# Attention-score stage of layer 0: index staging for the source-row gathers moved from Pool copies to SP-queue DMAs, mask scratch shared with `alpha`, larger dynamic DMA scratch

A Trainium2 kernel in raw Bass, reviewed for correctness before it was run.

## The reference

~~~python
import numpy as np
import jax
import jax.numpy as jnp
def _softmax(x, axis=-1):
    return jax.nn.softmax(x, axis=axis)
def _gelu(x):
    return jax.nn.gelu(x, approximate=True)
def _silu(x):
    return jax.nn.silu(x)
def _sigmoid(x):
    return jax.nn.sigmoid(x)
def _layernorm(x, axis=-1, eps=1e-05):
    m = jnp.mean(x, axis=axis, keepdims=True)
    v = jnp.var(x, axis=axis, keepdims=True)
    return (x - m) / jnp.sqrt(v + eps)
def _scatter_add(tgt, idx, src, axis=0):
    return tgt.at[idx].add(src)
def _segment_sum(src, seg, n):
    return jax.ops.segment_sum(src, seg, n)
kernel_name = 'mk_gnn_preln_d4_gnn_r8_c35749'
def setup_inputs(seed: int=0):
    np.random.seed(seed)
    _w = jnp.asarray
    def _rec_inputs():
        import jax
        import jax.numpy as jnp
        _gk = jax.random.key(seed)
        x = -0.0009044 + 1 * jax.random.normal(jax.random.fold_in(_gk, 1), (12500, 32), jnp.float32)
        src = jax.random.randint(jax.random.fold_in(_gk, 2), (200000,), 0, 12500, jnp.int32)
        dst = jax.random.randint(jax.random.fold_in(_gk, 3), (200000,), 0, 12500, jnp.int32)
        _o = jnp.argsort(dst, stable=True)
        src = src[_o]
        dst = dst[_o]
        edge_attr3_2x32 = -8.16379e-05 + 0.999858 * jax.random.normal(jax.random.fold_in(_gk, 12), (200000, 2, 32), jnp.float32)
        edge_attr_4 = 0.00086875 + 0.999764 * jax.random.normal(jax.random.fold_in(_gk, 13), (200000, 4), jnp.float32)
        edge_attr_8 = jax.random.uniform(jax.random.fold_in(_gk, 14), (200000, 8), jnp.float32, 0.0, 1)
        return (x, src, dst, edge_attr3_2x32, edge_attr_4, edge_attr_8)
    x, src, dst, edge_attr3_2x32, edge_attr_4, edge_attr_8 = _rec_inputs()
    def _L0_gnn_setup():
        import jax, jax.numpy as jnp
        import numpy as np
        N = 6250
        E = 200000
        H = 2
        F = 32
        IN = 32
        OUT = 32
        NEG_SLOPE = 0.2
        key = jax.random.key(seed)
        ks = jax.random.split(key, 11)
        s = 0.1
        return {'feat': jax.random.normal(ks[0], (N, IN), jnp.float32), 'r_feat': jax.random.normal(ks[1], (E, H, F), jnp.float32), 'src': jax.random.randint(ks[2], (E,), 0, N), 'dst': jax.random.randint(ks[3], (E,), 0, N), 'W1': jax.random.normal(ks[4], (IN, OUT), jnp.float32) * s, 'b1': jnp.zeros((OUT,), jnp.float32), 'W2s': jax.random.normal(ks[5], (IN, H * F), jnp.float32) * s, 'b2s': jnp.zeros((H * F,), jnp.float32), 'W2d': jax.random.normal(ks[6], (IN, H * F), jnp.float32) * s, 'b2d': jnp.zeros((H * F,), jnp.float32), 'attn': jax.random.normal(ks[7], (1, H, F), jnp.float32) * s}
    _L0_gnn_all = _L0_gnn_setup()
    _L0_gnn_in = {k: v for k, v in _L0_gnn_all.items() if k in ('W1', 'b1', 'W2s', 'b2s', 'W2d', 'b2d', 'attn')}
    del _L0_gnn_all
    def _L1_gnn_setup():
        import jax, jax.numpy as jnp
        import numpy as np
        N_NODES = 6250
        N_EDGES = 200000
        D_FEAT = 32
        key = jax.random.key(seed)
        kx, ke = jax.random.split(key)
        x = jax.random.normal(kx, (N_NODES, D_FEAT), dtype=jnp.float32)
        edge_index = jax.random.randint(ke, (2, N_EDGES), 0, N_NODES, dtype=jnp.int64)
        return {'x': x, 'edge_index': edge_index, 'num_nodes': N_NODES}
    _L1_gnn_all = _L1_gnn_setup()
    _L1_gnn_in = {k: v for k, v in _L1_gnn_all.items() if k in ()}
    del _L1_gnn_all
    def _L2_gnn_setup():
        import jax, jax.numpy as jnp
        import numpy as np
        N = 4096
        E = 65536
        MUL = 8
        NB = 8
        HR = 64
        NTP = 4 * MUL * MUL
        AVG_NEI = 16.0
        INV_SQRT3 = 1.0 / np.sqrt(3.0)
        ALPHA = 1.0 / np.sqrt(2.0 * MUL)
        key = jax.random.key(seed)
        ks = jax.random.split(key, 12)
        h = jax.random.normal(ks[0], (N, 4 * MUL), jnp.float32)
        edge_index = jax.random.randint(ks[1], (2, E), 0, N)
        edge_sh = jax.random.normal(ks[2], (E, 4), jnp.float32)
        edge_radial = jax.random.uniform(ks[3], (E, NB), jnp.float32)
        def lin(k, fi, fo):
            return (jax.random.normal(k, (fi, fo), jnp.float32) / np.sqrt(fi)).astype(jnp.float32)
        W1 = lin(ks[4], NB, HR)
        b1 = jnp.zeros((HR,), jnp.float32)
        W2 = lin(ks[5], HR, HR)
        b2 = jnp.zeros((HR,), jnp.float32)
        W3 = lin(ks[6], HR, NTP)
        b3 = jnp.zeros((NTP,), jnp.float32)
        Ws = jax.random.normal(ks[7], (MUL, MUL), jnp.float32)
        Wv = jax.random.normal(ks[8], (MUL, MUL), jnp.float32)
        return dict(h=h, edge_index=edge_index, edge_sh=edge_sh, edge_radial=edge_radial, n_atoms=N, W1=W1, b1=b1, W2=W2, b2=b2, W3=W3, b3=b3, Ws=Ws, Wv=Wv)
    _L2_gnn_all = _L2_gnn_setup()
    _L2_gnn_in = {k: v for k, v in _L2_gnn_all.items() if k in ('W1', 'b1', 'W2', 'b2', 'W3', 'b3', 'Ws', 'Wv')}
    del _L2_gnn_all
    def _L3_gnn_setup():
        import jax, jax.numpy as jnp
        import numpy as np
        N_NODES = 6250
        DEG = 16
        N_HEAD = 4
        F_IN = 32
        F_OUT = 32
        key = jax.random.key(seed)
        k_h, k_w, k_fw, k_fb = jax.random.split(key, 4)
        h = jax.random.normal(k_h, (N_NODES, F_IN), dtype=jnp.float32)
        src = jnp.repeat(jnp.arange(N_NODES, dtype=jnp.int64), DEG)
        offs = (jnp.arange(DEG, dtype=jnp.int64) + 1) * 97
        dst = (src.reshape(N_NODES, DEG) + offs[None, :]).reshape(-1) % N_NODES
        edge_index = jnp.stack([src, dst], axis=0)
        gain = 1.414
        bound_w = gain * np.sqrt(6.0 / (F_IN + F_OUT))
        w = jax.random.uniform(k_w, (N_HEAD, F_IN, F_OUT), jnp.float32, -bound_w, bound_w)
        bound_fc = np.sqrt(1.0 / (2 * F_OUT))
        fc_w = jax.random.uniform(k_fw, (1, 2 * F_OUT), jnp.float32, -bound_fc, bound_fc)
        fc_b = jax.random.uniform(k_fb, (1,), jnp.float32, -bound_fc, bound_fc)
        bias = jnp.zeros((F_OUT,), jnp.float32)
        return {'h': h, 'edge_index': edge_index, 'w': w, 'fc_w': fc_w, 'fc_b': fc_b, 'bias': bias}
    _L3_gnn_all = _L3_gnn_setup()
    _L3_gnn_in = {k: v for k, v in _L3_gnn_all.items() if k in ('w', 'fc_w', 'fc_b', 'bias')}
    del _L3_gnn_all
    return {'x': x, 'src': src, 'dst': dst, 'edge_attr3_2x32': edge_attr3_2x32, 'edge_attr_4': edge_attr_4, 'edge_attr_8': edge_attr_8, 'L0_gnn_W1': _L0_gnn_in['W1'], 'L0_gnn_b1': _L0_gnn_in['b1'], 'L0_gnn_W2s': _L0_gnn_in['W2s'], 'L0_gnn_b2s': _L0_gnn_in['b2s'], 'L0_gnn_W2d': _L0_gnn_in['W2d'], 'L0_gnn_b2d': _L0_gnn_in['b2d'], 'L0_gnn_attn': _L0_gnn_in['attn'], 'L2_gnn_W1': _L2_gnn_in['W1'], 'L2_gnn_b1': _L2_gnn_in['b1'], 'L2_gnn_W2': _L2_gnn_in['W2'], 'L2_gnn_b2': _L2_gnn_in['b2'], 'L2_gnn_W3': _L2_gnn_in['W3'], 'L2_gnn_b3': _L2_gnn_in['b3'], 'L2_gnn_Ws': _L2_gnn_in['Ws'], 'L2_gnn_Wv': _L2_gnn_in['Wv'], 'L3_gnn_w': _L3_gnn_in['w'], 'L3_gnn_fc_w': _L3_gnn_in['fc_w'], 'L3_gnn_fc_b': _L3_gnn_in['fc_b'], 'L3_gnn_bias': _L3_gnn_in['bias']}
def reference(x, src, dst, edge_attr3_2x32, edge_attr_4, edge_attr_8, L0_gnn_W1, L0_gnn_b1, L0_gnn_W2s, L0_gnn_b2s, L0_gnn_W2d, L0_gnn_b2d, L0_gnn_attn, L2_gnn_W1, L2_gnn_b1, L2_gnn_W2, L2_gnn_b2, L2_gnn_W3, L2_gnn_b3, L2_gnn_Ws, L2_gnn_Wv, L3_gnn_w, L3_gnn_fc_w, L3_gnn_fc_b, L3_gnn_bias):
    import jax
    import jax.numpy as jnp
    def _L0_gnn_ref(feat, r_feat, src, dst, W1, b1, W2s, b2s, W2d, b2d, attn):
        import jax, jax.numpy as jnp
        import numpy as np
        N = 6250
        E = 200000
        H = 2
        F = 32
        IN = 32
        OUT = 32
        NEG_SLOPE = 0.2
        n = feat.shape[0]
        feat_src = (feat @ W2s + b2s).reshape(n, H, F)
        feat_dst = (feat @ W2d + b2d).reshape(n, H, F)
        en = feat_src[src]
        ev = feat_dst[dst]
        e = jax.nn.leaky_relu(en + ev, negative_slope=NEG_SLOPE)
        e = jnp.sum(e * attn, axis=-1, keepdims=True)
        m = jax.ops.segment_max(e, dst, num_segments=n)
        m = jnp.where(jnp.isfinite(m), m, 0.0)
        ee = jnp.exp(e - m[dst])
        denom = jax.ops.segment_sum(ee, dst, num_segments=n)
        alpha = ee / jnp.maximum(denom[dst], 1e-09)
        msg = jax.nn.softmax(en * r_feat * alpha, axis=-1)
        g_agg = jax.ops.segment_sum(msg, dst, num_segments=n)
        g_sum = jnp.sum(g_agg, axis=1)
        rst = (feat + g_sum) @ W1 + b1
        return rst
    def _L1_gnn_ref(x, edge_index, num_nodes):
        import jax, jax.numpy as jnp
        import numpy as np
        N_NODES = 6250
        N_EDGES = 200000
        D_FEAT = 32
        src = edge_index[0]
        dst = edge_index[1]
        msgs = x[src]
        out = jax.ops.segment_sum(msgs, dst, num_segments=num_nodes)
        return out
    def _L2_gnn_ref(h, edge_index, edge_sh, edge_radial, n_atoms, W1, b1, W2, b2, W3, b3, Ws, Wv):
        import jax, jax.numpy as jnp
        import numpy as np
        N = 4096
        E = 65536
        MUL = 8
        NB = 8
        HR = 64
        NTP = 4 * MUL * MUL
        AVG_NEI = 16.0
        INV_SQRT3 = 1.0 / np.sqrt(3.0)
        ALPHA = 1.0 / np.sqrt(2.0 * MUL)
        src, dst = (edge_index[0], edge_index[1])
        x = jax.nn.silu(edge_radial @ W1 + b1)
        x = jax.nn.silu(x @ W2 + b2)
        tpw = x @ W3 + b3
        P = MUL * MUL
        W00 = tpw[:, 0 * P:1 * P].reshape(-1, MUL, MUL)
        W110 = tpw[:, 1 * P:2 * P].reshape(-1, MUL, MUL)
        W01 = tpw[:, 2 * P:3 * P].reshape(-1, MUL, MUL)
        W10 = tpw[:, 3 * P:4 * P].reshape(-1, MUL, MUL)
        hs = h[:, :MUL]
        hv = h[:, MUL:].reshape(-1, MUL, 3)
        hs_e = hs[src]
        hv_e = hv[src]
        sh0 = edge_sh[:, 0]
        sh1 = edge_sh[:, 1:4]
        m0 = ALPHA * (jnp.einsum('eu,euw->ew', hs_e * sh0[:, None], W00) + INV_SQRT3 * jnp.einsum('eui,ei,euw->ew', hv_e, sh1, W110))
        m1 = ALPHA * (jnp.einsum('eu,ei,euw->ewi', hs_e, sh1, W01) + jnp.einsum('eui,euw->ewi', hv_e * sh0[:, None, None], W10))
        messages = jnp.concatenate([m0, m1.reshape(-1, 3 * MUL)], axis=-1)
        agg = jax.ops.segment_sum(messages, dst, num_segments=n_atoms) / np.sqrt(AVG_NEI)
        self0 = hs @ Ws / np.sqrt(MUL)
        self1 = jnp.einsum('nui,uw->nwi', hv, Wv) / np.sqrt(MUL)
        h_self = jnp.concatenate([self0, self1.reshape(-1, 3 * MUL)], axis=-1)
        return h_self + agg
    def _L3_gnn_ref(h, edge_index, w, fc_w, fc_b, bias):
        import jax, jax.numpy as jnp
        import numpy as np
        N_NODES = 6250
        DEG = 16
        N_HEAD = 4
        F_IN = 32
        F_OUT = 32
        n_head, f_in, f_out = w.shape
        n = h.shape[0]
        src, dst = (edge_index[0], edge_index[1])
        hp = jnp.einsum('nf,hfo->hno', h, w)
        w_src = fc_w[0, :f_out]
        w_dst = fc_w[0, f_out:]
        a_src = jnp.einsum('hnf,f->hn', hp, w_src)
        a_dst = jnp.einsum('hnf,f->hn', hp, w_dst)
        e = a_src[:, src] + a_dst[:, dst] + fc_b[0]
        e = jax.nn.leaky_relu(e, negative_slope=0.2)
        seg_max = jax.ops.segment_max(e.T, src, num_segments=n)
        e = jnp.exp(e - seg_max.T[:, src])
        seg_sum = jax.ops.segment_sum(e.T, src, num_segments=n)
        att = e / seg_sum.T[:, src]
        msg = att[:, :, None] * hp[:, dst, :]
        agg = jax.vmap(lambda m: jax.ops.segment_sum(m, src, num_segments=n))(msg)
        out = agg.mean(axis=0) + bias
        return out
    edge_index = jnp.stack([src, dst])
    h = jnp.maximum(_layernorm(x, axis=-1), 0.0)
    x = x + _L0_gnn_ref(h, edge_attr3_2x32, src, dst, L0_gnn_W1, L0_gnn_b1, L0_gnn_W2s, L0_gnn_b2s, L0_gnn_W2d, L0_gnn_b2d, L0_gnn_attn)
    h = jnp.maximum(_layernorm(x, axis=-1), 0.0)
    x = x + _L1_gnn_ref(h, edge_index, 12500)
    h = jnp.maximum(_layernorm(x, axis=-1), 0.0)
    x = x + _L2_gnn_ref(h, edge_index, edge_attr_4, edge_attr_8, 12500, L2_gnn_W1, L2_gnn_b1, L2_gnn_W2, L2_gnn_b2, L2_gnn_W3, L2_gnn_b3, L2_gnn_Ws, L2_gnn_Wv)
    h = jnp.maximum(_layernorm(x, axis=-1), 0.0)
    x = x + _L3_gnn_ref(h, edge_index, L3_gnn_w, L3_gnn_fc_w, L3_gnn_fc_b, L3_gnn_bias)
    return x
_drawn_inputs = setup_inputs
def setup_inputs(seed=0):
    import zlib
    import numpy as np
    out = dict(_drawn_inputs(seed))
    spreads = {'L0_gnn_b1': (0.0, 0.1),
     'L0_gnn_b2s': (0.0, 0.8),
     'L0_gnn_b2d': (0.0, 2.0),
     'L2_gnn_b1': (0.0, 0.8),
     'L2_gnn_b2': (0.0, 2.0),
     'L2_gnn_b3': (0.0, 2.0),
     'L3_gnn_bias': (0.0, 2.0)}
    factors = {'edge_attr3_2x32': 8.0,
     'edge_attr_4': 3.409,
     'edge_attr_8': 8.0,
     'L0_gnn_W2s': 8.0,
     'L0_gnn_W2d': 8.0,
     'L0_gnn_attn': 8.0,
     'L2_gnn_W1': 4.125,
     'L2_gnn_W2': 3.942,
     'L2_gnn_W3': 3.946,
     'L3_gnn_fc_w': 200.0,
     'L2_gnn_Ws': 60.92,
     'L2_gnn_Wv': 30.067,
     'L3_gnn_w': 35.775}
    for name, (base, spread) in spreads.items():
        noise = np.random.default_rng([zlib.crc32(name.encode()), seed]).standard_normal(out[name].shape)
        drawn = base * np.exp(spread * noise) if base else spread * noise
        out[name] = jnp.asarray(drawn.astype(out[name].dtype))
    for name, factor in factors.items():
        out[name] = (out[name] * factor).astype(out[name].dtype)
    return out
~~~

## The kernel before

This version passed the check below.

Parts that the change does not touch are left out, as marked.

~~~python
import concourse.bass as bass
from concourse import mybir
from contextlib import ExitStack
F32 = mybir.dt.float32
I32 = mybir.dt.int32
BF16 = mybir.dt.bfloat16
ALU = mybir.AluOpType
ACT = mybir.ActivationFunctionType
AX = mybir.AxisListType
NODES, REAL_EDGES, FEAT = 12500, 200000, 32
EP = 128
EDGES = EP * 1568
COLS = EDGES // EP
CH = 16
PAIRS = COLS // (2 * CH)
NP = 128
NB = -(-NODES // NP)
TAIL = NODES - (NB - 1) * NP
NPAD = NB * NP
GR = 4
GROUPS = CH // GR
BIG = 1.0e30
HEADS0, HEADS3 = 2, 4
ATT = HEADS3 * FEAT
ATT_SUMS = ATT + HEADS3
ATT_ROW = ATT_SUMS + HEADS3
class Chain:
    def __init__(self, eng, sem):
        self.eng, self.sem, self.n = eng, sem, 0
    def link(self, ins):
# ... lines 31 to 35 left out
    def until(self, n):
        self.eng.wait_ge(self.sem, n)
    def join(self):
        self.eng.wait_ge(self.sem, self.n)
    def step(self, ins):
        self.link(ins)
        self.join()
    def restart(self):
        if self.n:
            self.join()
            self.eng.sem_clear(self.sem)
            self.n = 0
class Kernel:
    def __init__(self, nc, stack):
        self.nc, self.stack, self.sems, self.used, self.owned = nc, stack, {}, [], 0
    def sem(self, name):
        if name not in self.sems:
            self.sems[name] = self.stack.enter_context(self.nc.semaphore(name))
# ... lines 54 to 56 left out
    def own(self, name):
        self.owned += 1
        return self.stack.enter_context(self.nc.semaphore(f"{name}_{self.owned}"))
    def recycle(self):
        names, self.used = self.used, []
        with self.nc.Block() as block:
            @block.sync
            def _(sp):
                for name in names:
                    sp.sem_clear(self.sems[name])
    def wait(self, eng, who, *needs):
        ticking = False
        values = [value if isinstance(value, int) else eng.to_reg(value) for value in needs[1::2]]
        for sem, value in zip(needs[0::2], values):
            if isinstance(value, int):
                if value > 0:
                    eng.wait_ge(sem, value)
            else:
                eng.wait_ge(sem, value)
                ticking = True
        if ticking:
            eng.sem_inc(self.sem("tick_" + who), 1)
def pairs(eng, body, first=0, end=PAIRS, ahead=False):
    if first == 0:
        body(0)
        first = 1
    with eng.Fori(first, end - ahead) as i:
        body(i)
    for i in range(end - ahead, end):
        body(i)
def turns(eng, body, first=0, end=PAIRS):
    if first == 0:
        body(0, 0)
        body(1, 1)
        first = 2
    with eng.Fori(0, (end - first) // 2) as j:
        body(2 * j + first, 0)
        body(2 * j + first + 1, 1)
    if (end - first) % 2:
        body(end - 1, 0)
def known_ge(t, n):
    return isinstance(t, int) and t >= n
def first_chunk(t):
    return isinstance(t, int) and t == 0
def first_pair(t):
    return isinstance(t, int) and t < 2
def cols(t):
    return bass.ds(t * CH, CH)
def cols2(i):
    return bass.ds(i * (2 * CH), 2 * CH)
def build(nc, A, out):
    top = ExitStack()
    with top:
        K = Kernel(nc, top)
        names = {}
        def once(name):
            names[name] = names.get(name, 0) + 1
            return name if names[name] == 1 else f"{name}_{names[name]}"
        def sb(stack, name, shape, dt=F32):
            return stack.enter_context(nc.sbuf_tensor(once(name), shape, dt))
        def ps(stack, name, shape, dt=F32):
            return stack.enter_context(nc.psum_tensor(once(name), shape, dt))
        def dram(name, shape, dt=F32):
            return nc.dram_tensor(name, shape, dt, kind="Internal").ap()
        x = sb(top, "x", [NP, NB, FEAT])
        h = sb(top, "h", [NP, NB, FEAT])
        ident = sb(top, "ident", [128, 128])
        identb = sb(top, "identb", [128, 128], BF16)
        ones = sb(top, "ones", [128, 128])
        before = sb(top, "before", [128, 128])
# ... lines 127 to 130 left out
        zeros = sb(top, "zeros", [EP, 784])
        src_i = sb(top, "src_i", [EP, COLS], I32)
        dst_i = sb(top, "dst_i", [EP, COLS], I32)
        last_dst = sb(top, "last_dst", [NP, NB], I32)
# ... lines 135 to 157 left out
        def node_rows(ap):
            return ap.rearrange("(b l) f -> l b f", l=NP)
        with ExitStack() as st:
            iota_i = sb(st, "iota_i", [128, 128], I32)
            pbase_i = sb(st, "pbase_i", [128, 1], I32)
# ... lines 163 to 168 left out
            def _(sp):
                sp.dma_start(src_i[:, :], edge_rows(A["src"])).then_inc(loaded, 16)
                sp.dma_start(dst_i[:, :], edge_rows(A["dst"])).then_inc(loaded, 16)
                full = (NB - 1) * NP
# ... lines 173 to 175 left out
                sp.wait_ge(loaded, 64)
            @block.gpsimd
            def _(pool):
                c = Chain(pool, chain_p)
                nc.gpsimd.iota(iota_i[:, :], [[1, 128]], base=0, channel_multiplier=0).then_inc(iotas, 1)
                nc.gpsimd.iota(pbase_i[:, :], [[0, 1]], base=0, channel_multiplier=COLS).then_inc(iotas, 1)
                nc.gpsimd.iota(node_i[:, :], [[NP, NB]], base=0, channel_multiplier=1).then_inc(iotas, 1)
                c.link(nc.gpsimd.memset(ident[:, :], 0.0))
                c.step(nc.gpsimd.memset(before[:, :], 0.0))
                nc.gpsimd.affine_select(out=ident[:, :], in_=ident[:, :], compare_op=ALU.not_equal, fill=1.0,
                                        base=0, pattern=[[-1, 128]], channel_multiplier=1).then_inc(made, 1)
                nc.gpsimd.affine_select(out=before[:, :], in_=before[:, :], compare_op=ALU.is_ge, fill=1.0,
                                        base=0, pattern=[[-1, 128]], channel_multiplier=1).then_inc(made, 1)
                c.restart()
            @block.vector
            def _(dve):
                nc.vector.memset(zeros[:, :], 0.0)
                nc.vector.memset(x[:, NB - 1, :], 0.0).then_inc(zeroed, 1)
                nc.vector.memset(zbias[:, :], 0.0)
                nc.vector.memset(ones[:, :], 1.0)
                dve.wait_ge(iotas, 3)
                nc.vector.tensor_copy(node_of[:, :], node_i[:, :])
                nc.vector.tensor_copy(iota_row[:, :], iota_i[:, :])
                nc.vector.tensor_copy(pbase[:, :], pbase_i[:, :])
                dve.wait_ge(made, 2)
                nc.vector.tensor_copy(identb[:, :], ident[:, :])
        K.recycle()
        class EdgeMasks:
            def __init__(self, name, first_keys, last_keys):
                self.first_keys, self.last_keys = first_keys, last_keys
                self.cont = sb(top, "cont_" + name, [EP, COLS])
                self.endrow = sb(top, "endrow_" + name, [EP, 1], I32)
                self.fwd_row = sb(top, "fwd_row_" + name, [128, EP])
                self.fwd_all = sb(top, "fwd_all_" + name, [128, EP])
            def scratch(self, st, ends=None, rows=None):
                self.ends = ends
                self.first_seg = ends.first_seg if ends else sb(st, "first_seg", [EP, COLS])
                self.key = sb(st, "key", [EP, COLS])
                self.nxt_i = sb(st, "nxt_i", [EP, 1], I32)
                self.nxt = sb(st, "nxt", [EP, 1])
                self.prv_i = sb(st, "prv_i", [EP, 1], I32)
                self.prv = sb(st, "prv", [EP, 1])
                self.goes_on = sb(st, "goes_on", [EP, 4])
                self.length = sb(st, "length", [EP, 1])
                self.diag = sb(st, "diag", [EP, 2, EP])
                self.rows = ps(st, "rows", [128, 2, 512]) if rows is None else rows
                self.edge_in, self.filled, self.diags, self.rowed = (K.sem(n) for n in ("edge_in", "edge_filled", "edge_diags", "edge_rowed"))
            def load(self, sp):
                sp.wait_ge(self.filled, 1)
                sp.dma_start(self.nxt_i[0:EP - 1, :], self.first_keys[1:EP, :], allow_slow_non_contiguous=True).then_inc(self.edge_in, 16)
                sp.dma_start(self.prv_i[1:EP, :], self.last_keys[0:EP - 1, :], allow_slow_non_contiguous=True).then_inc(self.edge_in, 16)
            def turn(self, pe):
                pe.wait_ge(self.diags, 2)
                for k in range(2):
                    nc.tensor.matmul(self.rows[:, k, 0:EP], ones[0:EP, :], self.diag[:, k, :], start=True, stop=True).then_inc(self.rowed, 1)
            def make(self, dve, c, key_i):
                cont, key, first_seg, length, rows, ends = self.cont, self.key, self.first_seg, self.length, self.rows, self.ends
                c.step(nc.vector.memset(self.prv_i[:, :], -1))
                nc.vector.memset(self.nxt_i[:, :], -1).then_inc(self.filled, 1)
                c.step(nc.vector.tensor_copy(key[:, :], key_i))
                c.step(nc.vector.tensor_tensor(cont[:, 1:COLS], key[:, 1:COLS], key[:, 0:COLS - 1], ALU.is_equal))
                c.link(nc.vector.memset(first_seg[:, 0:1], 1.0))
                c.link(nc.vector.tensor_tensor_scan(first_seg[:, 1:COLS], cont[:, 1:COLS], cont[:, 1:COLS], 1.0, ALU.mult, ALU.min))
                if ends:
                    c.link(nc.vector.memset(ends.last_seg[:, COLS - 1:COLS], 1.0))
                    c.link(nc.vector.tensor_tensor_scan(ends.last_seg[:, 0:COLS - 1][:, ::-1], cont[:, 1:COLS][:, ::-1], cont[:, 1:COLS][:, ::-1],
                                                        1.0, ALU.mult, ALU.min))
                c.join()
# ... lines 244 to 248 left out
                c.step(nc.vector.tensor_copy(self.nxt[:, :], self.nxt_i[:, :]))
                c.link(nc.vector.tensor_tensor(cont[:, 0:1], key[:, 0:1], self.prv[:, :], ALU.is_equal))
                c.step(nc.vector.tensor_tensor(self.goes_on[:, 0:1], key[:, COLS - 1:COLS], self.nxt[:, :], ALU.is_equal))
                nc.vector.tensor_scalar(self.diag[:, 0, :], ident[0:EP, 0:EP], self.goes_on[:, 0:1], None, ALU.mult).then_inc(self.diags, 1)
                nc.vector.tensor_scalar(self.diag[:, 1, :], ident[0:EP, 0:EP], first_seg[:, COLS - 1:COLS], None, ALU.mult).then_inc(self.diags, 1)
                dve.wait_ge(self.rowed, 2)
                c.step(nc.vector.tensor_copy(self.fwd_row[:, :], rows[:, 0, 0:EP]))
                c.step(nc.vector.tensor_tensor(self.fwd_all[:, :], self.fwd_row[:, :], rows[:, 1, 0:EP], ALU.mult))
                if ends:
                    c.link(nc.vector.memset(ends.bwd_row[:, 0:1], 0.0))
                    c.step(nc.vector.tensor_copy(ends.bwd_row[:, 1:EP], rows[:, 0, 0:EP - 1]))
                    c.step(nc.vector.tensor_tensor(ends.bwd_all[:, :], ends.bwd_row[:, :], rows[:, 1, 0:EP], ALU.mult))
        class SegmentEnds:
            def __init__(self, st):
# ... lines 263 to 269 left out
        SET = 14
        SETS = NB // SET
        sums_in = [K.own(f"sums_in{g}") for g in range(SETS)]
        sum_rounds = []
        def node_stage(begin, finish, n_out=FEAT, operand=None, weights=None, gather=None, normal=None, then=None, stores=None):
# ... lines 275 to 277 left out
            with ExitStack() as st:
# ... lines 279 to 302 left out
                def _(sp):
# ... lines 304 to 309 left out
                    for g, at in enumerate(sets):
                        if stores:
                            sp.wait_ge(done, g + 1)
                            for target, source in stores(at):
                                sp.dma_start(target, source).then_inc(stored, 16)
                                sent += 1
                    if sent:
                        sp.wait_ge(stored, 16 * sent)
                @block.gpsimd
                def _(pool):
# ... lines 320 to 418 left out
        def mend_sums(table, width):
            final = edge_rows(table)[:, COLS - 1, :]
            with ExitStack() as st:
# ... lines 422 to 442 left out
                def _(dve):
# ... lines 444 to 450 left out
                    dve.wait_ge(got, 16)
                    nc.vector.tensor_tensor(fixed[:, :], back[:, :], ends[:, :], ALU.add).then_inc(mended, 1)
                    c.restart()
                @block.gpsimd
                def _(pool):
                    pool.indirect_dma_start(ends[:, :], None, table, bass.IndirectOffsetOnAxis(ap=by_dst.endrow[:, 0:1], axis=0)).then_inc(got, 16)
                    pool.wait_ge(mended, 1)
                    pool.wait_ge(loaded, 16)
                    pool.indirect_dma_start(table, bass.IndirectOffsetOnAxis(ap=by_dst.endrow[:, 0:1], axis=0), fixed[:, :], None).then_inc(put_back, 16)
                    pool.wait_ge(put_back, 16)
            K.recycle()
        class SegmentSums:
# ... lines 463 to 485 left out
            def carry(self, c, k):
                return c.mark(nc.vector.tensor_copy(self.fresh[k][:, :, 0], self.run[1 - k][:, :, CH]))
            def scan(self, dve, c, t, k, carried=False, settle=True):
                if not carried:
                    self.carry(c, k)
# ... lines 491 to 498 left out
            def store(self, act, t, k, i):
                if k == 0:
                    K.wait(act, "act", self.scanned, t + 1, self.stored, i * 16)
                else:
                    K.wait(act, "act", self.scanned, t + 1)
# ... lines 504 to 507 left out
                if k == 1:
                    K.wait(act, "act", self.copied, t + 1)
                    act.dma_start(self.table[:, cols2(i), :], self.rows[:, :, :]).then_inc(self.stored, 16)
            def finish(self, act):
                act.wait_ge(self.stored, 16 * PAIRS)
        class RowSums:
            def __init__(self, st, table, buffers=1):
# ... lines 515 to 545 left out
            def store(self, act, t, k, i):
                if k == 0:
                    K.wait(act, "act", self.scanned, t + 1, self.stored, i * 16)
                else:
                    K.wait(act, "act", self.scanned, t + 1)
                nc.scalar.copy(self.rows[:, k * CH:(k + 1) * CH, :], self.run[k][:, :, :].rearrange("p f c -> p c f")).then_inc(self.copied, 1)
                if k == 1:
                    K.wait(act, "act", self.copied, t + 1)
                    act.dma_start(self.table[:, cols2(i), :], self.rows[:, :, :]).then_inc(self.stored, 16)
            def finish(self, act):
                act.wait_ge(self.stored, 16 * PAIRS)
        class Spread:
            def __init__(self, st, width, table, masks, psum=False):
                self.masks, self.psum = masks, psum
                self.width, self.whole, self.table = width, table, edge_rows(table[0:EDGES, :])
# ... lines 561 to 581 left out
            PLACED = 16 * (NB + 1)
            def start(self):
# ... lines 584 to 586 left out
                return [last, nc.vector.tensor_copy(first, self.init[:, :])]
            def load(self, eng, who, p):
                K.wait(eng, who, self.laid, 2 * p)
                eng.dma_start(self.raw[:, :, :], self.table[:, cols2(p), :]).then_inc(self.raw_in, 16)
            def lay(self, act, t, k, i):
                K.wait(act, "act", self.spread, t - 1)
# ... lines 593 to 687 left out
        def load(pairs_):
            loaded = K.sem("loaded")
            with nc.Block() as block:
                @block.sync
                def _(sp):
# ... lines 693 to 698 left out
        ends_stack = ExitStack()
        dst_ends = SegmentEnds(ends_stack)
        e0 = ExitStack()
        alpha = sb(e0, "alpha", [EP, HEADS0, COLS])
        lo_s = sb(e0, "lo_s", [EP, COLS], BF16)
        hi_s = sb(e0, "hi_s", [EP, COLS], BF16)
        fd_stack = ExitStack()
        f_d = sb(fd_stack, "f_d", [NP, NB, 64])
        with ExitStack() as st:
            w = sb(st, "w_sd", [FEAT, 128])
            bias = sb(st, "b_sd", [NP, 128])
# ... lines 710 to 712 left out
            def project(c, at, product):
                for half, f in enumerate((f_s, f_d)):
                    side = slice(64 * half, 64 * half + 64)
                    c.link(nc.vector.tensor_tensor(f[:, at, :], product[:, :, side], bias[:, side].unsqueeze(1).to_broadcast([NP, SET, 64]), ALU.add))
            node_stage(lambda c, at: None, project, 128, h, w[:, :], normal="before",
                       stores=lambda at: [(node_rows(tab_s0)[:, at, :], f_s[:, at, :]), (node_rows(tab_d0)[:, at, :], f_d[:, at, :])])
        FILL = 6272
        PIECES = COLS * 64 // FILL + COLS * HEADS3 // FILL
        EARLY = 12
        with ExitStack() as st:
            lo_d = sb(st, "lo_d", [EP, COLS], BF16)
            hi_d = sb(st, "hi_d", [EP, COLS], BF16)
            bits = sb(st, "bits", [EP, COLS], I32)
            attn = sb(st, "attn", [EP, 64])
            idx = [sb(st, f"idx{k}", [EP, 2 * CH], I32) for k in range(2)]
            en = [sb(st, f"en{k}", [EP, 2 * CH, 64]) for k in range(2)]
            en_back = sb(st, "en_back", [EP, 2 * CH, 64])
            zw = ps(st, "zw", [EP, CH, 64])
            fifth = sb(st, "fifth", [EP, CH, 64])
            iota_ps = ps(st, "iota_ps", [EP, 512])
            hot_lo = [sb(st, f"hot_lo{k}", [EP, CH, 128], BF16) for k in range(2)]
            hot_hi = [sb(st, f"hot_hi{k}", [EP, CH, NB], BF16) for k in range(2)]
            counts = sb(st, "counts", [NP, NB])
            block_tot = sb(st, "block_tot", [NP, NB])
            start_of = sb(st, "start_of", [NP, NB])
            end_f = sb(st, "end_f", [NP, NB])
            cnt_ps = ps(st, "cnt_ps", [NP, 512])[:, 0:NB]
            sum_ps = ps(st, "sum_ps", [NP, 512])
            tot_ps, pre_ps = sum_ps[:, 0:NB], sum_ps[:, 128:128 + NB]
            ev = Spread(st, 64, ev_rows, by_dst, psum=True)
            by_dst.scratch(st, dst_ends, zw[:, :, :].rearrange("p (n c) f -> p n (c f)", n=2))
            gathered = [K.own(f"gathered{k}") for k in range(2)]
            placed = K.own("placed")
            stored, back_in, indexed = K.sem("stored"), K.sem("back_in"), K.sem("indexed")
            cleared, added, tilted, scored, hots, counted, copied, summed, starts, chain_v, loaded = (
                K.sem(n) for n in ("cleared", "added", "tilted", "scored", "hots", "counted", "copied", "summed", "starts", "chain_v", "loaded"))
            block = st.enter_context(nc.Block())
            BOTH = 2 * CH * 16
            @block.sync
            def _(sp):
                sp.dma_start(attn[:, :], on_all(A["L0_gnn_attn"].rearrange("a h f -> (a h f)"), EP)).then_inc(loaded, 16)
                by_dst.load(sp)
                def body(p, s):
                    K.wait(sp, "sp", gathered[s], p * (BOTH // 2) + (BOTH // 2 if s else BOTH), stored, 16 * p)
                    sp.dma_start(edge_rows(en_rows)[:, cols2(p), :], en[s][:, :, :]).then_inc(stored, 16)
                turns(sp, body)
                sp.wait_ge(stored, 16 * PAIRS)
            @block.gpsimd
            def _(pool):
                def body(p, s):
                    K.wait(pool, "pool", stored, 16 * (p - 1))
                    nc.gpsimd.tensor_copy(idx[s][:, :], src_i[:, cols2(p)]).then_inc(indexed, 1)
                    K.wait(pool, "pool", indexed, p + 1)
                    for g in range(2 * CH):
                        pool.indirect_dma_start(en[s][:, g, :], None, tab_s0,
                                                bass.IndirectOffsetOnAxis(ap=idx[s][:, g:g + 1], axis=0)).then_inc(gathered[s], 16)
                turns(pool, body, end=EARLY)
                pool.wait_ge(cleared, 16 * PIECES)
                pool.wait_ge(starts, 1)
                ev.place(pool, lambda b: f_d[:, b, :], first_dst, tab_d0, dst_i[:, 0:1], placed)
                turns(pool, body, first=EARLY)
            @block.scalar
            def _(act):
                zeroed_pieces = 0
                def bring(p):
                    K.wait(act, "act", added, 2 * p, stored, 16 * p + 16)
                    act.dma_start(en_back[:, :, :], edge_rows(en_rows)[:, cols2(p), :]).then_inc(back_in, 16)
                for table, width in ((ev_rows, 64), (own_rows, HEADS3)):
                    filled = edge_rows(table[0:EDGES, :]).rearrange("p c f -> p (c f)")
                    for n in range(COLS * width // FILL):
                        act.dma_start(filled[:, n * FILL:(n + 1) * FILL].rearrange("p (n r) -> p n r", r=zeros.shape[1]),
                                      zeros[:, :].unsqueeze(1).to_broadcast([EP, FILL // zeros.shape[1], zeros.shape[1]])).then_inc(cleared, 16)
                        zeroed_pieces += 1
                        act.wait_ge(cleared, 16 * zeroed_pieces)
                act.wait_ge(placed, ev.PLACED)
                bring(0)
                ev.load(act, "act", 0)
                ev.lay(act, 0, 0, 0)
                def body(i):
                    for k in range(2):
                        t = 2 * i + k
                        more = not known_ge(t, 2 * PAIRS - 1)
                        K.wait(act, "act", added, t + 1)
                        nc.scalar.mul(fifth[:, :, :], zw[:, :, :], 0.2).then_inc(tilted, 1)
                        if k and more:
                            bring(i + 1)
                        if more:
                            ev.lay(act, t + 1, 1 - k, i + k)
                        if k == 0 and not known_ge(t, 2 * PAIRS - 2):
                            ev.load(act, "act", i + 1)
                pairs(act, body, ahead=True)
            @block.tensor
            def _(pe):
                by_dst.turn(pe)
                for q in range(2):
                    nc.tensor.matmul(cnt_ps, zbias[:, :], zbias[:, 0:NB], start=True, stop=False)
                    def body(i):
                        for k in range(2):
                            t = 2 * i + k
                            K.wait(pe, "pe", hots, t + 1 + q * (2 * PAIRS))
                            for g in range(CH):
                                last = nc.tensor.matmul(cnt_ps, hot_lo[k][:, g, :], hot_hi[k][:, g, :], start=False, stop=False)
                            last.then_inc(counted, 1)
                    pairs(pe, body)
                    nc.tensor.matmul(cnt_ps, zbias[:, :], zbias[:, 0:NB], start=False, stop=True).then_inc(counted, 1)
                    pe.wait_ge(copied, q + 1)
                    nc.tensor.matmul(tot_ps, ones[:, :], counts[:, :], start=True, stop=True)
                    nc.tensor.matmul(pre_ps, before[:, :], counts[:, :], start=True, stop=True).then_inc(summed, 1)
            @block.vector
            def _(dve):
# ... lines 823 to 832 left out
                def hot(lo, hi, t, k):
                    nc.vector.tensor_tensor(hot_lo[k][:, :, :], iota_ps[:, 0:128].unsqueeze(1).to_broadcast([EP, CH, 128]),
                                            lo[:, cols(t)].unsqueeze(2).to_broadcast([EP, CH, 128]), ALU.is_equal)
                    nc.vector.tensor_tensor(hot_hi[k][:, :, :], iota_ps[:, 0:NB].unsqueeze(1).to_broadcast([EP, CH, NB]),
                                            hi[:, cols(t)].unsqueeze(2).to_broadcast([EP, CH, NB]), ALU.is_equal).then_inc(hots, 1)
                def prefix(q, first, last, has, base):
                    dve.wait_ge(counted, (q + 1) * (2 * PAIRS + 1))
                    c.step(nc.vector.tensor_copy(counts[:, :], cnt_ps))
                    dve.sem_inc(copied, 1)
# ... lines 842 to 872 left out
                def body(i):
                    for k in range(2):
                        t = 2 * i + k
                        K.wait(dve, "dve", counted, t + 2 * PAIRS)
                        ev.scan(dve, c, t, k)
                        K.wait(dve, "dve", back_in, i * 16 + 16)
# ... lines 879 to 885 left out
                        nc.vector.tensor_reduce(alpha[:, :, cols(t)].rearrange("p h c -> p c h"),
                                                zw[:, :, :].rearrange("p c (h f) -> p c h f", h=HEADS0), AX.X, ALU.add).then_inc(scored, 1)
                        K.wait(dve, "dve", scored, t + 1)
                        c.restart()
# ... lines 890 to 894 left out
        with ExitStack() as st:
# ... lines 896 to 920 left out
            S = RowSums(st, sums)
# ... lines 922 to 932 left out
            def _(sp):
                def body(i):
                    K.wait(sp, "sp", multiplied, 2 * i)
                    sp.dma_start(en[:, :, :], edge_rows(en_rows)[:, cols2(i), :]).then_inc(rows_in[0], 16)
                    sp.dma_start(r[:, :, :], edge_rows(A["edge_attr3_2x32"])[:, cols2(i), :, :].rearrange("p c h f -> p c (h f)")).then_inc(rows_in[1], 16)
                pairs(sp, body)
            @block.gpsimd
            def _(pool):
                def body(i):
                    for k in range(2):
                        t = 2 * i + k
                        K.wait(pool, "pool", posed, t + 1)
                        for g in range(CH):
                            pool.indirect_dma_start(by_src, bass.IndirectOffsetOnAxis(ap=pos_i[k][:, g:g + 1], axis=0),
                                                    ends[k][:, g, :], None).then_inc(sent[k], 16)
                pairs(pool, body)
                for k in range(2):
                    pool.wait_ge(sent[k], 16 * CH * PAIRS)
            @block.tensor
            def _(pe):
# ... lines 953 to 1147 left out
        def gather_rows(st):
# ... lines 1149 to 1151 left out
            gathered = [K.own(f"gathered{k}") for k in range(2)]
            def index(act, t, k):
                nc.scalar.copy(idx[k][:, :], src_i[:, cols(t)]).then_inc(indexed, 1)
            def gather(pool, k):
                for g in range(CH):
                    pool.indirect_dma_start(rows[k][:, g, :], None, tab_h,
                                            bass.IndirectOffsetOnAxis(ap=idx[k][:, g:g + 1], axis=0)).then_inc(gathered[k], 16)
            return rows, gathered, indexed, index, gather
        MUL, HID, TPW = 8, 64, 256
# ... lines 1161 to 1173 left out
        with ExitStack() as st:
            rows, gathered, indexed, index, gather = gather_rows(st)
            S = RowSums(st, sums, buffers=2)
# ... lines 1177 to 1202 left out
            def _(sp):
                sp.dma_start(b3[:, :], A["L2_gnn_b3"].unsqueeze(0)).then_inc(b3_in, 16)
                sp.dma_start(key[:, :, :], by_key).then_inc(key_in, 16)
                sp.dma_start(first_key[:, :], by_key[:, 0, 0:1], allow_slow_non_contiguous=True).then_inc(key_in, 16)
                sp.wait_ge(blank, 4)
# ... lines 1208 to 1220 left out
            def _(pool):
                def body(i):
                    for k in range(2):
                        t = 2 * i + k
                        K.wait(pool, "pool", indexed, t + 1)
                        gather(pool, k)
                pairs(pool, body)
# ... lines 1228 to 1289 left out
        with ExitStack() as st:
            rows, gathered, indexed, index, gather = gather_rows(st)
            S = RowSums(st, sums)
# ... lines 1293 to 1317 left out
            def _(sp):
                sp.dma_start(sh[:, :, :], edge_rows(A["edge_attr_4"])).then_inc(sh_in, 16)
                def body(i):
                    K.wait(sp, "sp", turned, 2 * i)
                    sp.dma_start(radial[:, :, :].rearrange("p k n -> p (k n)"),
                                 edge_rows(A["edge_attr_8"])[:, cols2(i), :].rearrange("p c f -> p (c f)")).then_inc(radial_in, 16)
                pairs(sp, body)
            @block.gpsimd
            def _(pool):
                def body(i):
                    for k in range(2):
                        t = 2 * i + k
                        K.wait(pool, "pool", indexed, t + 1, prepared, t - 1)
                        gather(pool, k)
                pairs(pool, body)
# ... lines 1333 to 1427 left out
            def _(dve):
# ... lines 1429 to 1498 left out
                pairs(dve, body, ahead=True)
                dve.wait_ge(laid, 2 * PAIRS)
                c = chains[1]
                c.until(S.begin(c, 1))
# ... lines 1503 to 1520 left out
        def mend_attention():
            wide = FEAT + 1
            heads = [wide, HEADS3, EP]
            with ExitStack() as st:
# ... lines 1525 to 1617 left out
                def _(pool):
                    pool.indirect_dma_start(ends[:, :], None, sums3, bass.IndirectOffsetOnAxis(ap=by_src_masks.endrow[:, 0:1], axis=0)).then_inc(got, 16)
                    pool.wait_ge(mended, 1)
                    pool.wait_ge(loaded, 16)
# ... lines 1622 to 1624 left out
        with ExitStack() as st:
# ... lines 1626 to 1635 left out
            S = SegmentSums(st, ATT_SUMS, sums3, [most[k][:, :, 1:CH + 1].rearrange("p h c -> p c h") for k in range(2)], psum=1)
# ... lines 1637 to 1649 left out
            def _(pool):
                own.place(pool, lambda b: a_src[:, b, :], first_src, tab_a3, first_key[:, 0:1], placed)
                def body(i):
                    for k in range(2):
                        t = 2 * i + k
                        K.wait(pool, "pool", indexed, t + 1, scored, t - 1)
                        for g in range(CH):
                            pool.indirect_dma_start(rows[k][:, g, :], None, tab_h3,
                                                    bass.IndirectOffsetOnAxis(ap=idx[k][:, g:g + 1], axis=0)).then_inc(gathered[k], 16)
                pairs(pool, body)
            @block.scalar
            def _(act):
                def index(t, k):
                    nc.scalar.copy(idx[k][:, :], ends_in[:, cols(t), 1]).then_inc(indexed, 1)
                act.wait_ge(keys_in, 16)
                for k in range(2):
# ... lines 1666 to 1741 left out
        K.recycle()
        with ExitStack() as st:
            agg3 = sb(st, "agg3", [NP, NB, ATT_ROW])
            share = sb(st, "share", [NP, NB, HEADS3])
            mend_attention()
            w = sb(st, "w_out", [ATT, FEAT])
            bias = sb(st, "b_out", [NP, FEAT])
            load([(w[:, :], A["L3_gnn_w"].rearrange("h f o -> (h f) o")), (bias[:, :], on_all(A["L3_gnn_bias"]))])
            def begin(c, at):
                weighted = agg3[:, at, 0:ATT].rearrange("p b (h f) -> p b h f", h=HEADS3)
                c.link(nc.vector.tensor_tensor(x[:, at, :], x[:, at, :], bias[:, :].unsqueeze(1).to_broadcast([NP, SET, FEAT]), ALU.add))
                c.step(nc.vector.reciprocal(share[:, at, :], agg3[:, at, ATT:ATT_SUMS]))
                c.step(nc.vector.tensor_tensor(share[:, at, :], share[:, at, :], has_src[:, at].unsqueeze(2).to_broadcast([NP, SET, HEADS3]), ALU.mult))
                c.link(nc.vector.tensor_tensor(weighted, weighted, share[:, at, :].unsqueeze(3).to_broadcast([NP, SET, HEADS3, FEAT]), ALU.mult))
            def finish(c, at, product):
                c.link(nc.vector.scalar_tensor_tensor(x[:, at, :], product, 1.0 / HEADS3, x[:, at, :], ALU.mult, ALU.add))
            def rows_out(at):
                if at.stop < NB:
                    return [(out[at.start * NP:at.stop * NP, :].rearrange("(b l) f -> l b f", l=NP), x[:, at, :])]
                full = (NB - 1) * NP
                return [(out[at.start * NP:full, :].rearrange("(b l) f -> l b f", l=NP), x[:, at.start:NB - 1, :]),
                        (out[full:NODES, :], x[0:TAIL, NB - 1, :])]
            node_stage(begin, finish, FEAT, agg3[:, :, 0:ATT], w[:, :], gather=(sums3, last_src, agg3), stores=rows_out)
_INS = ['x', 'src', 'dst', 'edge_attr3_2x32', 'edge_attr_4', 'edge_attr_8', 'L0_gnn_W1', 'L0_gnn_b1', 'L0_gnn_W2s', 'L0_gnn_b2s',
        'L0_gnn_W2d', 'L0_gnn_b2d', 'L0_gnn_attn', 'L2_gnn_W1', 'L2_gnn_b1', 'L2_gnn_W2', 'L2_gnn_b2', 'L2_gnn_W3', 'L2_gnn_b3',
        'L2_gnn_Ws', 'L2_gnn_Wv', 'L3_gnn_w', 'L3_gnn_fc_w', 'L3_gnn_fc_b', 'L3_gnn_bias']
def kernel(**inputs):
    import numpy as _np
    import concourse.bacc as _bacc
    from concourse import mybir as _mybir
    from concourse.bass_utils import run_bass_kernel_spmd as _run
    nc = _bacc.Bacc("TRN2", target_bir_lowering=False, num_devices=1)
    arrays, args = {}, {}
    for name in _INS:
        a = _np.ascontiguousarray(inputs[name])
        if a.shape[0] == REAL_EDGES:
            rest = [(0, EDGES - REAL_EDGES)] + [(0, 0)] * (a.ndim - 1)
            a = _np.pad(a, rest, constant_values=NPAD - 1 if name in ("src", "dst") else 0)
        arrays[f"in_{name}"] = a
        args[name] = nc.dram_tensor(f"in_{name}", a.shape, _mybir.dt.from_np(a.dtype), kind="ExternalInput").ap()
    out = nc.dram_tensor("out_x", (NODES, FEAT), F32, kind="ExternalOutput").ap()
    build(nc, args, out)
    r = _run(nc, [arrays], core_ids=[0])
    return r.results[0]["out_x"]
~~~

## The change

The change takes the index copies off the Pool queue, so that Pool issues gathers without first running a `tensor_copy` and waiting for it. SP prefetches the 32 index columns of pair p+2 into `idx[s]` as soon as the gathers of pair p have landed, and `turns` gains an `ahead` argument so that the last pairs can skip the prefetch. The dynamic DMA scratch is doubled so that more gather descriptors can be queued. Part of the space is recovered by letting the mask builder's `key` live in `alpha[:, 0, :]`.

~~~diff
--- before.py
+++ after.py
@@ -83,18 +83,19 @@
     with eng.Fori(first, end - ahead) as i:
         body(i)
     for i in range(end - ahead, end):
         body(i)
-def turns(eng, body, first=0, end=PAIRS):
+def turns(eng, body, first=0, end=PAIRS, ahead=0):
     if first == 0:
         body(0, 0)
         body(1, 1)
         first = 2
-    with eng.Fori(0, (end - first) // 2) as j:
+    rounds = (end - first - ahead) // 2
+    with eng.Fori(0, rounds) as j:
         body(2 * j + first, 0)
         body(2 * j + first + 1, 1)
-    if (end - first) % 2:
-        body(end - 1, 0)
+    for p in range(first + 2 * rounds, end):
+        body(p, p % 2)
 def known_ge(t, n):
     return isinstance(t, int) and t >= n
 def first_chunk(t):
     return isinstance(t, int) and t == 0
@@ -206,12 +207,12 @@
                 self.cont = sb(top, "cont_" + name, [EP, COLS])
                 self.endrow = sb(top, "endrow_" + name, [EP, 1], I32)
                 self.fwd_row = sb(top, "fwd_row_" + name, [128, EP])
                 self.fwd_all = sb(top, "fwd_all_" + name, [128, EP])
-            def scratch(self, st, ends=None, rows=None):
+            def scratch(self, st, ends=None, rows=None, key=None):
                 self.ends = ends
                 self.first_seg = ends.first_seg if ends else sb(st, "first_seg", [EP, COLS])
-                self.key = sb(st, "key", [EP, COLS])
+                self.key = sb(st, "key", [EP, COLS]) if key is None else key
                 self.nxt_i = sb(st, "nxt_i", [EP, 1], I32)
                 self.nxt = sb(st, "nxt", [EP, 1])
                 self.prv_i = sb(st, "prv_i", [EP, 1], I32)
                 self.prv = sb(st, "prv", [EP, 1])
@@ -739,9 +740,9 @@
             cnt_ps = ps(st, "cnt_ps", [NP, 512])[:, 0:NB]
             sum_ps = ps(st, "sum_ps", [NP, 512])
             tot_ps, pre_ps = sum_ps[:, 0:NB], sum_ps[:, 128:128 + NB]
             ev = Spread(st, 64, ev_rows, by_dst, psum=True)
-            by_dst.scratch(st, dst_ends, zw[:, :, :].rearrange("p (n c) f -> p n (c f)", n=2))
+            by_dst.scratch(st, dst_ends, zw[:, :, :].rearrange("p (n c) f -> p n (c f)", n=2), alpha[:, 0, :])
             gathered = [K.own(f"gathered{k}") for k in range(2)]
             placed = K.own("placed")
             stored, back_in, indexed = K.sem("stored"), K.sem("back_in"), K.sem("indexed")
             cleared, added, tilted, scored, hots, counted, copied, summed, starts, chain_v, loaded = (
@@ -754,16 +755,23 @@
                 by_dst.load(sp)
                 def body(p, s):
                     K.wait(sp, "sp", gathered[s], p * (BOTH // 2) + (BOTH // 2 if s else BOTH), stored, 16 * p)
                     sp.dma_start(edge_rows(en_rows)[:, cols2(p), :], en[s][:, :, :]).then_inc(stored, 16)
-                turns(sp, body)
+                    if not known_ge(p, PAIRS - 2):
+                        index(p + 2, s)
+                def index(p, s):
+                    sp.dma_start(idx[s][:, :], src_i[:, cols2(p)]).then_inc(indexed, 16)
+                for s in range(2):
+                    index(s, s)
+                turns(sp, body, ahead=2)
                 sp.wait_ge(stored, 16 * PAIRS)
             @block.gpsimd
             def _(pool):
                 def body(p, s):
-                    K.wait(pool, "pool", stored, 16 * (p - 1))
-                    nc.gpsimd.tensor_copy(idx[s][:, :], src_i[:, cols2(p)]).then_inc(indexed, 1)
-                    K.wait(pool, "pool", indexed, p + 1)
+                    if first_chunk(p):
+                        K.wait(pool, "pool", indexed, 32)
+                    else:
+                        K.wait(pool, "pool", stored, 16 * (p - 1), indexed, 16 * p + 16)
                     for g in range(2 * CH):
                         pool.indirect_dma_start(en[s][:, g, :], None, tab_s0,
                                                 bass.IndirectOffsetOnAxis(ap=idx[s][:, g:g + 1], axis=0)).then_inc(gathered[s], 16)
                 turns(pool, body, end=EARLY)
@@ -1769,9 +1777,9 @@
     import numpy as _np
     import concourse.bacc as _bacc
     from concourse import mybir as _mybir
     from concourse.bass_utils import run_bass_kernel_spmd as _run
-    nc = _bacc.Bacc("TRN2", target_bir_lowering=False, num_devices=1)
+    nc = _bacc.Bacc("TRN2", target_bir_lowering=False, num_devices=1, dynamic_dma_scratch_size=32768)
     arrays, args = {}, {}
     for name in _INS:
         a = _np.ascontiguousarray(inputs[name])
         if a.shape[0] == REAL_EDGES:
~~~

## The check

The check is the build for the chip, then a run in the instruction-level simulator with its race detector on. The run must end, and the outputs must be finite and agree with the reference within bounds. The ways it can end:

A. it passes
B. a data race: two accesses to the same memory (SBUF, PSUM or DRAM) that nothing orders, a PSUM bank conflict among them
C. a semaphore race: a wait that different increments can meet, or an increment or clear that is not ordered with a wait and can change what the wait sees
D. deadlock or hang: instructions wait on each other for ever, whether the build finds the cycle, the simulator stops, or the run times out
E. NaN or inf turns up in an output or on the way
F. wrong values: finite, but they differ from the reference by more than the check allows
G. a read of memory that was never written or still holds another tile's data, or an access out of bounds
H. the build refuses the kernel: no space, an operand or instruction that the hardware rules do not allow, or a check of the builder such as low-precision accumulation
I. the chip stops the program with an error

## The review, before the run

**Trip counts.** `PAIRS` is 49. For SP, `rounds = (49 - 2 - 2) // 2 = 22`, so the loop covers pairs 2 to 45 and the unrolled tail covers 46, 47 and 48. `index(p + 2, s)` runs in the loop up to pair 47. Body 46 issues `index(48, 0)`, and `known_ge(p, 47)` stops bodies 47 and 48. Every index pair 0 to 48 is loaded once, with the right parity. For Pool, `end=EARLY` covers 0 to 11 with an empty tail, and `first=EARLY` covers 12 to 47 and then 48 with s=0. Safe.

**`idx[s]` reuse.** SP overwrites `idx[s]` after `gathered[s]` reaches `p*256+512` (s=0) or `p*256+256` (s=1). That is the full total of every gather that read that buffer. Safe.

**`en[s]` reuse.** Pool still waits `stored, 16 * (p - 1)`, so the store of pair p-2 has finished. Safe.

**Deadlock.** `index(0)` and `index(1)` follow `by_dst.load(sp)`, which needs only an early DVE memset. `index(p)` follows the store of p-2, which needs the gathers of p-2 and the earlier stores. There is no cycle, including across the `cleared`/`starts`/`place` interval after pair 11.

**`key` in `alpha[:, 0, :]`.** The shape is [EP, COLS] and contiguous. The visible reads of `key` in `make` end with a `c.step`. `alpha` is first visibly written by the later `tensor_reduce` on the same engine. Safe as far as the shown lines go.

**Space.** If the default scratch is 16 KiB, as the Trainium skill's "SBUF — State Buffer" gives it, the setting takes 16 KiB more per partition. The alias gives back 6272 bytes in this stage only. Other stages need their own slack, and the omitted allocations prevent an exact sum.

**`indexed`, the place that deserves the least trust.** It used to count Pool instructions, one at a time and in order. It now counts SP DMAs that share one semaphore, and SP never waits on it. Pool waits `indexed, 16 * p + 16`.

Trace pair p. `index(p)` is issued after the store of p-2 has been issued. `index(p+1)` is issued from SP body p-1. That body waits for the gathers of p-1 and for `stored >= 16*(p-1)`, which is the store of p-2, issued before `index(p)`. Neither condition shows that `index(p)` has landed: the gathers of p-1 depend only on the wait at `16*p`. Pool's wait for pair p does not hold back `index(p+1)` either.

So two index DMAs can be in flight while Pool waits:
- At p=2 the threshold is 48 from a base of 32. Increments of `index(2)`, of `index(3)`, or a mixture can meet it.
- At p=12 Pool has been away placing rows. `index(12)` and `index(13)` have both been issuable for a long time, and the count can be 224 against a threshold of 208.

The Trainium skill's "DMA: Bandwidth & Descriptors" says that completion is not FIFO per issuing engine. It also says that two in-flight DMAs sharing a semaphore can satisfy a wait before the earlier one has landed.

The code avoids this pattern elsewhere. `gathered` is split by buffer, `rows_in` is split by tensor, and `stored` is serialised by its own wait. The first pair here waits for 32, because `index(0)` and `index(1)` are both outstanding. The same overlap returns for each later neighbouring pair without that cover. One semaphore per `idx` buffer would close it.

In the usual timing `index(p)` is a small copy that lands well before the gathers of p-1 finish, so values would probably come out right. If the detector takes DMAs of one queue as ordered, the version passes. If it requires the increments behind a wait to be unambiguous, it reports `indexed`.

**Numerics.** These are unchanged: the same int32 index columns are copied byte for byte.

Chances: A 0.32, B 0.07, C 0.48, D 0.02, E 0.01, F 0.01, G 0.01, H 0.07, I 0.01.

Forecast: C

## The result

The version failed with a semaphore race.

~~~text
SemaphoreRace: SP (I-555) increments semaphore 141:indexed from 48 to 64 and is not ordered after Pool (I-845)'s wait for it >= 48, which can be met by SP (I-551) (incremented it to 48) and also by this update: on hardware the wait may pass after either.
~~~

## The repair

A later version passed the same check. Against the failing version:

~~~diff
--- before.py
+++ after.py
@@ -738,45 +738,43 @@
             start_of = sb(st, "start_of", [NP, NB])
             end_f = sb(st, "end_f", [NP, NB])
             cnt_ps = ps(st, "cnt_ps", [NP, 512])[:, 0:NB]
             sum_ps = ps(st, "sum_ps", [NP, 512])
             tot_ps, pre_ps = sum_ps[:, 0:NB], sum_ps[:, 128:128 + NB]
             ev = Spread(st, 64, ev_rows, by_dst, psum=True)
             by_dst.scratch(st, dst_ends, zw[:, :, :].rearrange("p (n c) f -> p n (c f)", n=2), alpha[:, 0, :])
             gathered = [K.own(f"gathered{k}") for k in range(2)]
             placed = K.own("placed")
-            stored, back_in, indexed = K.sem("stored"), K.sem("back_in"), K.sem("indexed")
+            stored, back_in = K.sem("stored"), K.sem("back_in")
+            indexed = [K.sem(f"indexed{s}") for s in range(2)]
             cleared, added, tilted, scored, hots, counted, copied, summed, starts, chain_v, loaded = (
                 K.sem(n) for n in ("cleared", "added", "tilted", "scored", "hots", "counted", "copied", "summed", "starts", "chain_v", "loaded"))
             block = st.enter_context(nc.Block())
             BOTH = 2 * CH * 16
             @block.sync
             def _(sp):
                 sp.dma_start(attn[:, :], on_all(A["L0_gnn_attn"].rearrange("a h f -> (a h f)"), EP)).then_inc(loaded, 16)
                 by_dst.load(sp)
                 def body(p, s):
                     K.wait(sp, "sp", gathered[s], p * (BOTH // 2) + (BOTH // 2 if s else BOTH), stored, 16 * p)
                     sp.dma_start(edge_rows(en_rows)[:, cols2(p), :], en[s][:, :, :]).then_inc(stored, 16)
                     if not known_ge(p, PAIRS - 2):
                         index(p + 2, s)
                 def index(p, s):
-                    sp.dma_start(idx[s][:, :], src_i[:, cols2(p)]).then_inc(indexed, 16)
+                    sp.dma_start(idx[s][:, :], src_i[:, cols2(p)]).then_inc(indexed[s], 16)
                 for s in range(2):
                     index(s, s)
                 turns(sp, body, ahead=2)
                 sp.wait_ge(stored, 16 * PAIRS)
             @block.gpsimd
             def _(pool):
                 def body(p, s):
-                    if first_chunk(p):
-                        K.wait(pool, "pool", indexed, 32)
-                    else:
-                        K.wait(pool, "pool", stored, 16 * (p - 1), indexed, 16 * p + 16)
+                    K.wait(pool, "pool", stored, 16 * (p - 1), indexed[s], 8 * p + (16 - 8 * s))
                     for g in range(2 * CH):
                         pool.indirect_dma_start(en[s][:, g, :], None, tab_s0,
                                                 bass.IndirectOffsetOnAxis(ap=idx[s][:, g:g + 1], axis=0)).then_inc(gathered[s], 16)
                 turns(pool, body, end=EARLY)
                 pool.wait_ge(cleared, 16 * PIECES)
                 pool.wait_ge(starts, 1)
                 ev.place(pool, lambda b: f_d[:, b, :], first_dst, tab_d0, dst_i[:, 0:1], placed)
                 turns(pool, body, first=EARLY)
             @block.scalar
~~~

## Why

**The lines.** The change made SP load the index columns with `sp.dma_start(idx[s][:, :], src_i[:, cols2(p)]).then_inc(indexed, 16)`. A single `indexed` counts the loads of both buffers. Pool waits `K.wait(pool, "pool", stored, 16 * (p - 1), indexed, 16 * p + 16)`, a total over both parities. In the version before, Pool made the copies itself, each one followed by Pool's wait for `p + 1`, so no later increment could get ahead of a wait.

**The message.**
- A threshold of 48 is `16 * p + 16` at p = 2.
- `index(0)` and `index(1)` bring the count to 32. `index(2)`, issued at the end of SP body 0, takes it to 48. `index(3)`, issued at the end of SP body 1, takes it to 64.
- The instruction numbers agree. SP bodies 0 and 1 are unrolled, so their wait values are plain integers and no tick is added. After `index(2)`, body 1 issues two waits, the store of pair 1 and `index(3)`, which is four instructions. I-551 to I-555 is also four.

**The missing order.** Before `index(3)`, SP body 1 waits for `gathered[1]` to reach 1·256 + 256 = 512 and for `stored` to reach 16. The first says that Pool's gathers of pair 1 have landed. Those needed only `indexed` ≥ 32. The second says that the store of pair 0 has landed.

Neither says that Pool has passed its wait for pair 2, nor that `index(2)` has landed. So the increments of `index(3)` can arrive while Pool still waits for 48, and increments of either load can lift the count over it. What Pool needs is `index(2)` in particular, because it is about to read `idx[0]`. The same pattern returns at every later pair that has a following load.

**The repair.** The lines that remove the fault are these three:
- `indexed = [K.sem(f"indexed{s}") for s in range(2)]`
- the increment on `indexed[s]`
- the threshold `8 * p + (16 - 8 * s)`

For s = 0 the threshold is 16, 32, 48 at p = 0, 2, 4. For s = 1 it is 16, 32, 48 at p = 1, 3, 5. Each is 16 times the loads of that buffer up to pair p.

The next increment of the same semaphore is `index(p + 2, s)`. SP issues it only after `gathered[s]` shows that pair p's gathers have landed, and Pool issued those after its wait for pair p. So each semaphore has at most one load in flight, and the next increment is ordered after the wait. This cures the ambiguity and does more than silence the report.

Dropping the `first_chunk` branch follows from the split: `index(0)` and `index(1)` no longer share a count, so waiting for 32 is not needed. At p = 0 `stored` gets −16 and at p = 1 it gets 0, and `K.wait` skips both.

The `ahead` argument of `turns`, `key` in `alpha[:, 0, :]` and `dynamic_dma_scratch_size=32768` are unchanged in the version that passed. They have nothing to do with this fault.

**Not settled.** The run shows neither whether values would ever have gone wrong nor whether the checker would accept another form of ordering, such as SP waiting for `index(p)` to land before it issues `index(p + 1)` (not run).

## On a chip

It could do harm on a chip: the Trainium skill's "DMA: Bandwidth & Descriptors" says that completion is not FIFO per issuing engine and that two DMAs in flight on one semaphore can satisfy a wait before the earlier has fully landed. Pool would then gather with some old indices in `idx[s]` and fetch wrong rows of `tab_s0` with no error. By the code the window looks narrow, since `index(p)` is small and `index(p + 1)` is issued behind the much larger store of pair p−1; no chip run is shown.

## The review in hindsight

The review named the cause and the letter. The deciding step was to ask what holds `index(p+1)` back, instead of only whether the totals agree: "Neither condition shows that `index(p)` has landed: the gathers of p-1 depend only on the wait at `16*p`", followed by "Pool's wait for pair p does not hold back `index(p+1)` either."

Its first worked case, "At p=2 the threshold is 48 from a base of 32", is the one the tool reported. Its proposed "One semaphore per `idx` buffer" is the repair that passed. It also read the special wait for 32 at the first pair as a sign that two loads are outstanding there, and saw that later pairs lacked the same cover.

One point left open is the condition "If the detector takes DMAs of one queue as ordered, the version passes", which left 0.32 on a pass. The page it had just cited denies that order on the chip but does not say what the detector assumes; the message shows that the detector does not take that order as given.

## What to carry to other kernels

When a copy made by the waiting engine becomes a DMA issued from another queue, its completion count is no longer kept in order with the waits by that engine's own program. For each wait on a DMA's count, find the next increment of the same semaphore and the line that keeps it from being issued until that wait has passed or the increments it counts have landed; matching totals are not enough. With double buffers loaded ahead by DMA, give each buffer its own semaphore, and check that the refill of a buffer is issued only after that buffer's readers have finished: that wait is what orders the next increment after the consumer's wait.
